# Hand-over of the activation slots at the end of phase 1: slot order of the x groups, early loading of x1, and the split of the query weight

A Trainium2 kernel in raw Bass, reviewed for correctness before it was run.

## The reference

~~~python
import numpy as np
import jax
import jax.numpy as jnp
def _softmax(x, axis=-1):
    return jax.nn.softmax(x, axis=axis)
def _gelu(x):
    return jax.nn.gelu(x, approximate=True)
def _silu(x):
    return jax.nn.silu(x)
def _sigmoid(x):
    return jax.nn.sigmoid(x)
def _layernorm(x, axis=-1, eps=1e-05):
    m = jnp.mean(x, axis=axis, keepdims=True)
    v = jnp.var(x, axis=axis, keepdims=True)
    return (x - m) / jnp.sqrt(v + eps)
def _scatter_add(tgt, idx, src, axis=0):
    return tgt.at[idx].add(src)
def _segment_sum(src, seg, n):
    return jax.ops.segment_sum(src, seg, n)
kernel_name = 'mk_decoder_preln_d1_seqx_r2_3ebc81'
def setup_inputs(seed: int=0):
    np.random.seed(seed)
    _w = jnp.asarray
    def _rec_inputs():
        import jax
        import jax.numpy as jnp
        _rk = jax.random.key(seed)
        x = -0.0002928 + 1 * jax.random.normal(jax.random.fold_in(_rk, 1), (4, 2048, 512), jnp.float32)
        _lenS = 2048 - jax.random.randint(jax.random.fold_in(_rk, 7), (4,), 0, max(1, 2048 // 4) + 1, jnp.int32)
        _lenS2 = 77 - jax.random.randint(jax.random.fold_in(_rk, 8), (4,), 0, max(1, 77 // 4) + 1, jnp.int32)
        _ctx_1024P = jax.random.normal(jax.random.fold_in(_rk, 11), (4, 16, 512), jnp.float32)
        _ctx_1024c = jax.random.dirichlet(jax.random.fold_in(_rk, 511), 0.3 * jnp.ones((16,), jnp.float32), (4, 77))
        _ctx_1024t = jnp.einsum('bsk,bkd->bsd', _ctx_1024c, _ctx_1024P)
        _ctx_1024t = _ctx_1024t * jax.lax.rsqrt(jnp.mean(jnp.square(_ctx_1024t)) + 1e-12) * 0.953939
        ctx_1024 = 4.13588e-05 + 0.999923 * (_ctx_1024t + 0.3 * jax.random.normal(jax.random.fold_in(_rk, 611), (4, 77, 512), jnp.float32))
        return (x, ctx_1024)
    x, ctx_1024 = _rec_inputs()
    def _L0_attn_setup():
        import math
        import jax, jax.numpy as jnp
        import numpy as np
        from numpy.linalg import eigh
        H_STATE = 64
        N_FEAT = 512
        P_BLOCKS = N_FEAT // H_STATE
        DT_MIN, DT_MAX = (0.001, 0.1)
        def make_DPLR_HiPPO(N):
            Pv = np.sqrt(1 + 2 * np.arange(N))
            A = Pv[:, None] * Pv[None, :]
            A = -(np.tril(A) - np.diag(np.arange(N)))
            Plr = np.sqrt(np.arange(N) + 0.5)
            S = A + Plr[:, None] * Plr[None, :]
            S_diag = np.diagonal(S)
            Lambda_real = np.mean(S_diag) * np.ones_like(S_diag)
            Lambda_imag, V = eigh(S * -1j)
            return (Lambda_real + 1j * Lambda_imag, V)
        key = jax.random.key(seed)
        k_x, k_dt = jax.random.split(key)
        T, B = (1024, 8)
        xs = jax.random.normal(k_x, (T, B, N_FEAT), dtype=jnp.float32)
        Lambda, V = make_DPLR_HiPPO(H_STATE)
        log_Lambda_real = jnp.log(-jnp.asarray(Lambda.real, dtype=jnp.float32))
        Lambda_imag = jnp.asarray(Lambda.imag, dtype=jnp.float32)
        V = jnp.asarray(V, dtype=jnp.complex64)
        Vinv = jnp.conj(V).T
        log_dt = jax.random.uniform(k_dt, (H_STATE,), dtype=jnp.float32) * (math.log(DT_MAX) - math.log(DT_MIN) + math.log(DT_MIN))
        return {'xs': xs, 'log_dt': log_dt, 'log_Lambda_real': log_Lambda_real, 'Lambda_imag': Lambda_imag, 'V': V, 'Vinv': Vinv}
    _L0_attn_all = _L0_attn_setup()
    _L0_attn_in = {k: v for k, v in _L0_attn_all.items() if k in ('log_dt', 'log_Lambda_real', 'Lambda_imag', 'V', 'Vinv')}
    del _L0_attn_all
    def _L0_xattn_setup():
        import jax, jax.numpy as jnp
        import numpy as np
        D_MODEL = 512
        N_HEADS = 16
        D_HEAD = D_MODEL // N_HEADS
        key = jax.random.key(seed)
        ks = jax.random.split(key, 6)
        query = jax.random.normal(ks[0], (2, 1024, D_MODEL), dtype=jnp.float32)
        context = jax.random.normal(ks[1], (2, 2048, D_MODEL), dtype=jnp.float32)
        s = 1.0 / np.sqrt(D_MODEL)
        Wq = jax.random.normal(ks[2], (D_MODEL, D_MODEL), dtype=jnp.float32) * s
        Wk = jax.random.normal(ks[3], (D_MODEL, D_MODEL), dtype=jnp.float32) * s
        Wv = jax.random.normal(ks[4], (D_MODEL, D_MODEL), dtype=jnp.float32) * s
        Wo = jax.random.normal(ks[5], (D_MODEL, D_MODEL), dtype=jnp.float32) * s
        return {'query': query, 'context': context, 'Wq': Wq, 'Wk': Wk, 'Wv': Wv, 'Wo': Wo}
    _L0_xattn_all = _L0_xattn_setup()
    _L0_xattn_in = {k: v for k, v in _L0_xattn_all.items() if k in ('Wq', 'Wk', 'Wv', 'Wo')}
    del _L0_xattn_all
    def _L0_ffn_setup():
        import jax, jax.numpy as jnp
        import numpy as np
        D_MODEL = 512
        EXPANSION = 4
        D_HIDDEN = D_MODEL * EXPANSION
        NUM_STAGES = int(np.log2(D_HIDDEN))
        def butterfly(y, weights, dim):
            lead = y.shape[:-1]
            for stage in range(weights.shape[0]):
                s = 2 ** stage
                nb = dim // (2 * s)
                yr = y.reshape(*lead, nb, 2, s)
                a = yr[..., 0, :]
                b = yr[..., 1, :]
                w = weights[stage].reshape(nb, s, 2, 2)
                na = w[..., 0, 0] * a + w[..., 0, 1] * b
                nb2 = w[..., 1, 0] * a + w[..., 1, 1] * b
                y = jnp.stack([na, nb2], axis=-2).reshape(*lead, dim)
            return y
        key = jax.random.key(seed)
        ks = jax.random.split(key, 6)
        B, S = (4, 1024)
        x = jax.random.normal(ks[0], (B, S, D_MODEL), jnp.float32)
        W_exp = jax.random.normal(ks[1], (D_MODEL, D_HIDDEN), jnp.float32) * 0.02
        b_exp = jnp.zeros((D_HIDDEN,), jnp.float32)
        up_weights = jax.random.normal(ks[2], (NUM_STAGES, D_HIDDEN // 2, 2, 2), jnp.float32) * 0.02
        up_bias = jnp.zeros((D_HIDDEN,), jnp.float32)
        down_weights = jax.random.normal(ks[3], (NUM_STAGES, D_HIDDEN // 2, 2, 2), jnp.float32) * 0.02
        W_con = jax.random.normal(ks[4], (D_HIDDEN, D_MODEL), jnp.float32) * 0.02
        b_con = jnp.zeros((D_MODEL,), jnp.float32)
        down_bias = jnp.zeros((D_MODEL,), jnp.float32)
        return dict(x=x, W_exp=W_exp, b_exp=b_exp, up_weights=up_weights, up_bias=up_bias, down_weights=down_weights, W_con=W_con, b_con=b_con, down_bias=down_bias)
    _L0_ffn_all = _L0_ffn_setup()
    _L0_ffn_in = {k: v for k, v in _L0_ffn_all.items() if k in ('W_exp', 'b_exp', 'up_weights', 'up_bias', 'down_weights', 'W_con', 'b_con', 'down_bias')}
    del _L0_ffn_all
    return {'x': x, 'ctx_1024': ctx_1024, 'L0_attn_log_dt': _L0_attn_in['log_dt'], 'L0_attn_log_Lambda_real': _L0_attn_in['log_Lambda_real'], 'L0_attn_Lambda_imag': _L0_attn_in['Lambda_imag'], 'L0_attn_V': _L0_attn_in['V'], 'L0_attn_Vinv': _L0_attn_in['Vinv'], 'L0_xattn_Wq': _L0_xattn_in['Wq'], 'L0_xattn_Wk': _L0_xattn_in['Wk'], 'L0_xattn_Wv': _L0_xattn_in['Wv'], 'L0_xattn_Wo': _L0_xattn_in['Wo'], 'L0_ffn_W_exp': _L0_ffn_in['W_exp'], 'L0_ffn_b_exp': _L0_ffn_in['b_exp'], 'L0_ffn_up_weights': _L0_ffn_in['up_weights'], 'L0_ffn_up_bias': _L0_ffn_in['up_bias'], 'L0_ffn_down_weights': _L0_ffn_in['down_weights'], 'L0_ffn_W_con': _L0_ffn_in['W_con'], 'L0_ffn_b_con': _L0_ffn_in['b_con'], 'L0_ffn_down_bias': _L0_ffn_in['down_bias']}
def reference(x, ctx_1024, L0_attn_log_dt, L0_attn_log_Lambda_real, L0_attn_Lambda_imag, L0_attn_V, L0_attn_Vinv, L0_xattn_Wq, L0_xattn_Wk, L0_xattn_Wv, L0_xattn_Wo, L0_ffn_W_exp, L0_ffn_b_exp, L0_ffn_up_weights, L0_ffn_up_bias, L0_ffn_down_weights, L0_ffn_W_con, L0_ffn_b_con, L0_ffn_down_bias):
    import jax
    import jax.numpy as jnp
    def _L0_attn_ref(xs, log_dt, log_Lambda_real, Lambda_imag, V, Vinv):
        import math
        import jax, jax.numpy as jnp
        import numpy as np
        from numpy.linalg import eigh
        H_STATE = 64
        N_FEAT = 512
        P_BLOCKS = N_FEAT // H_STATE
        DT_MIN, DT_MAX = (0.001, 0.1)
        def make_DPLR_HiPPO(N):
            Pv = np.sqrt(1 + 2 * np.arange(N))
            A = Pv[:, None] * Pv[None, :]
            A = -(np.tril(A) - np.diag(np.arange(N)))
            Plr = np.sqrt(np.arange(N) + 0.5)
            S = A + Plr[:, None] * Plr[None, :]
            S_diag = np.diagonal(S)
            Lambda_real = np.mean(S_diag) * np.ones_like(S_diag)
            Lambda_imag, V = eigh(S * -1j)
            return (Lambda_real + 1j * Lambda_imag, V)
        T, B = (xs.shape[0], xs.shape[1])
        shape = xs.shape
        x = xs.reshape(T, B, P_BLOCKS, H_STATE).astype(jnp.complex64)
        dt = jnp.exp(log_dt)
        Lambda_real = -jnp.exp(log_Lambda_real)
        A = jnp.exp((Lambda_real + 1j * Lambda_imag) * dt)
        Vinv_dt = Vinv * dt[:, None]
        u = jnp.einsum('hk,tbpk->tbph', Vinv_dt, x)
        def step(z, u_t):
            y = A * z + u_t
            z_new = jnp.einsum('hk,bpk->bph', V, y)
            return (z_new, z_new)
        z0 = jnp.zeros((B, P_BLOCKS, H_STATE), dtype=jnp.complex64)
        _, ys = jax.lax.scan(step, z0, u)
        return 2.0 * ys.real.reshape(shape)
    def _L0_xattn_ref(query, context, Wq, Wk, Wv, Wo):
        import jax, jax.numpy as jnp
        import numpy as np
        D_MODEL = 512
        N_HEADS = 16
        D_HEAD = D_MODEL // N_HEADS
        B, T_q, D = query.shape
        T_c = context.shape[1]
        Q = (query @ Wq.T).reshape(B, T_q, N_HEADS, D_HEAD)
        K = (context @ Wk.T).reshape(B, T_c, N_HEADS, D_HEAD)
        V = (context @ Wv.T).reshape(B, T_c, N_HEADS, D_HEAD)
        scale = jnp.sqrt(jnp.asarray(D_HEAD, dtype=query.dtype))
        scores = jnp.einsum('bqhd,bkhd->bhqk', Q, K) / scale
        attn = jax.nn.softmax(scores, axis=-1)
        out = jnp.einsum('bhqk,bkhd->bqhd', attn, V).reshape(B, T_q, D)
        return out @ Wo.T
    def _L0_ffn_ref(x, W_exp, b_exp, up_weights, up_bias, down_weights, W_con, b_con, down_bias):
        import jax, jax.numpy as jnp
        import numpy as np
        D_MODEL = 512
        EXPANSION = 4
        D_HIDDEN = D_MODEL * EXPANSION
        NUM_STAGES = int(np.log2(D_HIDDEN))
        def butterfly(y, weights, dim):
            lead = y.shape[:-1]
            for stage in range(weights.shape[0]):
                s = 2 ** stage
                nb = dim // (2 * s)
                yr = y.reshape(*lead, nb, 2, s)
                a = yr[..., 0, :]
                b = yr[..., 1, :]
                w = weights[stage].reshape(nb, s, 2, 2)
                na = w[..., 0, 0] * a + w[..., 0, 1] * b
                nb2 = w[..., 1, 0] * a + w[..., 1, 1] * b
                y = jnp.stack([na, nb2], axis=-2).reshape(*lead, dim)
            return y
        h = jnp.einsum('bsd,dh->bsh', x, W_exp) + b_exp
        h = butterfly(h, up_weights, D_HIDDEN)
        h = jax.nn.gelu(h + up_bias, approximate=False)
        h = butterfly(h, down_weights, D_HIDDEN)
        y = jnp.einsum('bsh,hd->bsd', h, W_con) + b_con
        return y + down_bias
    x = x + _L0_attn_ref(_layernorm(x, axis=-1), L0_attn_log_dt, L0_attn_log_Lambda_real, L0_attn_Lambda_imag, L0_attn_V, L0_attn_Vinv)
    x = x + _L0_xattn_ref(_layernorm(x, axis=-1), ctx_1024, L0_xattn_Wq, L0_xattn_Wk, L0_xattn_Wv, L0_xattn_Wo)
    x = x + _L0_ffn_ref(_layernorm(x, axis=-1), L0_ffn_W_exp, L0_ffn_b_exp, L0_ffn_up_weights, L0_ffn_up_bias, L0_ffn_down_weights, L0_ffn_W_con, L0_ffn_b_con, L0_ffn_down_bias)
    return x
_drawn_inputs = setup_inputs
def setup_inputs(seed=0):
    import zlib
    import numpy as np
    out = dict(_drawn_inputs(seed))
    spreads = {'L0_attn_log_Lambda_real': (-0.6931471824645996, 0.6),
     'L0_ffn_b_exp': (0.0, 0.1),
     'L0_ffn_up_bias': (0.0, 0.1),
     'L0_ffn_b_con': (0.0, 0.1),
     'L0_ffn_down_bias': (0.0, 0.1)}
    factors = {}
    for name, (base, spread) in spreads.items():
        noise = np.random.default_rng([zlib.crc32(name.encode()), seed]).standard_normal(out[name].shape)
        drawn = base * np.exp(spread * noise) if base else spread * noise
        out[name] = jnp.asarray(drawn.astype(out[name].dtype))
    for name, factor in factors.items():
        out[name] = (out[name] * factor).astype(out[name].dtype)
    return out
~~~

## The kernel before

This version passed the check below.

Parts that the change does not touch are left out, as marked.

~~~python
import concourse.bass as bass
from concourse import mybir
from contextlib import ExitStack
import math
def decoder_layer(nc, x, ctxT, log_dt, log_re, lam_im, vt, vinv, wqT, wkT, wvT, woT, wexpT, bexp, upbias,
                  lo_up, lo_dn, hi_up, hi_dn, wcon, bcon, dbias, ident_in, out):
    F32, F32R, I32 = mybir.dt.float32, mybir.dt.float32r, mybir.dt.int32
    ALU = mybir.AluOpType
    ACT = mybir.ActivationFunctionType
    AX = mybir.AxisListType
    P = 128
    NB, S, D = x.shape
    HS = vt.shape[0]
    L = ctxT.shape[2] // x.shape[0]
    HID = wexpT.shape[0]
    NH = 16
    HD = D // NH
    KC = D // P
    HPC = P // HD
    CK = HPC * L
    LP = L + L % 2
    KT = CK - 2 * P
    KB = P // 2
    KU = KB + 2
    CKP = 2 * P + KU
    VW = [2 * HD, HPC * HD, HPC * HD]
    V_AT = [0, VW[0], VW[0] + VW[1], sum(VW)]
    assert 2 * L <= P + L and 2 * P < CK <= 2 * P + KB
    MC = HID // P
    LOS = 7
    HIS = 4
    LOW = lo_up.shape[1]
    GT = 512
    LG = P // MC
    XS = 5
    STAGES = 8
    T = GT // P
    NG = NB * S // GT
    GB = S // GT
    EPS = 1e-5
    SCALE = 1.0 / math.sqrt(HD)
    MAGIC = 1.5 * 2.0 ** 23
    C1, C2 = 6.28125, 0.001934051513671875
    C3 = 2 * math.pi - C1 - C2
    PI_CLAMP = 3.1415925
    LN2_HI, LN2_LO = 0.693145751953125, 1.428606765330187e-06
    EXP_SERIES = [1.0 / math.factorial(k) for k in range(7, 0, -1)]
    EXP_MAX = 87.0
    x_g = x.rearrange("t (g p) d -> g p t d", p=P)
    x1_d = nc.dram_tensor("x1_scratch", [NB * S, D], F32).ap()
    x2_d = nc.dram_tensor("x2_scratch", [NB * S, D], F32).ap()
    x1_st = x1_d.rearrange("(t g p) d -> g p t d", t=NB, p=P)
    x1_ld = x1_d.rearrange("(g t p) d -> g p t d", t=T, p=P)
    x2_g = x2_d.rearrange("(g t p) d -> g p t d", t=T, p=P)
    out_g = out.rearrange("b s d -> (b s) d").rearrange("(g t p) d -> g p t d", t=T, p=P)
    kt_d = nc.dram_tensor("kt_scratch", [2, P, KC, NB * L], F32).ap()
    VT = -(-NB * L // P)
    v_rows = [min(P, NB * L - P * i) for i in range(VT)]
    v_d = nc.dram_tensor("v_scratch", [2, NB * L, D], F32).ap()
    wl_d = nc.dram_tensor("wlow_scratch", [HID, D], F32).ap()
    wh_d = nc.dram_tensor("whigh_scratch", [HID, D], F32).ap()
    wu_d = nc.dram_tensor("wu_scratch", [MC, P, D], F32).ap()
    wd_d = nc.dram_tensor("wd_scratch", [MC, P, D], F32).ap()
    b_d = [nc.dram_tensor(n, [4, D], F32).ap() for n in ("blow_scratch", "bhigh_scratch")]
    PROD, HC, HW = 7, MC // 2, D // 2
    UNITS = HC * PROD
    NP = NG // 2
    WB, RING, GR = 2, 7, 4
    wup_d = nc.dram_tensor("wup_scratch", [P, UNITS, 2, HW], F32).ap()
    wdn_d = nc.dram_tensor("wdn_scratch", [P, UNITS, 2, HW], F32).ap()
    raw = lambda a: a.bitcast(F32)
    rows = lambda w: w.rearrange("(k p) n -> p k n", p=P)
    base = -(-nc.sbuf_base // 64) * 64
# ... lines 74 to 98 left out
    r1 = Region(after_keep)
    xa = r1.put("xa", [P, XS, T, D], F32)
    wa_at = r1.at
    xu = r1.put("xu", [P, MC, D], F32)
# ... lines 103 to 160 left out
    r2 = Region(after_keep)
    x1 = r2.put("x1", [P, 4, T, D], F32)
    free_first = r2.at
    wqh = r2.put("wqh", [P, KC, D], F32R)
    wq_raw = nc.alloc_sbuf_tensor_at("wq_raw", [P, KC, D], F32, offset=r2.at)
    wql = r2.put("wql", [P, KC, D], F32R)
    xn2 = r2.put("xn2", [P, T, D], F32)
    xt2h = r2.put("xt2h", [P, KC, GT], F32R)
# ... lines 169 to 199 left out
    X = r3.put("X", [P, 2 * T, D], F32)
# ... lines 201 to 212 left out
    U = nc.alloc_sbuf_tensor_at("U", [P, 4, GT], F32, offset=after_keep + 4 * T * D)
# ... lines 214 to 230 left out
    G = [[nc.alloc_sbuf_tensor_at(f"G{q}_{c}", [P, GT], F32, offset=places[4 * c + q]) for c in range(HC)] for q in range(4)]
# ... lines 232 to 235 left out
    with ExitStack() as ctx:
        def sem(name):
            return ctx.enter_context(nc.semaphore(name))
        ps = ctx.enter_context(nc.psum_tensor("ps", [P, 8, 512], F32))
# ... lines 240 to 256 left out
        stage_out = [sem(f"stage_out{i}") for i in range(STAGES)]
        x_loaded, x1_stored = [sem(f"x_loaded{i}") for i in range(XS)], sem("x1_stored")
        ln_step, ln_var, ln_pow, ln_ready = sem("ln_step"), sem("ln_var"), sem("ln_pow"), sem("ln_ready")
        half_ready, xn1_ready = sem("half_ready"), sem("xn1_ready")
        t1_done, hi1_done, lo1_done = sem("t1_done"), sem("hi1_done"), sem("lo1_done")
        s5_done, x1_ready = sem("s5_done"), sem("x1_ready")
        x1_loaded, x2_stored = sem("x1_loaded"), sem("x2_stored")
        wq_loaded, wq_hi, wq_lo = sem("wq_loaded"), sem("wq_hi"), sem("wq_lo")
        wo_loaded, wo_hi, wo_lo = sem("wo_loaded"), sem("wo_hi"), sem("wo_lo")
        k_zero, v_zero, k_loaded, v_loaded = sem("k_zero"), sem("v_zero"), sem("k_loaded"), sem("v_loaded")
# ... lines 267 to 286 left out
        LN_STEPS = 4
        HB = 2
        P_SLOT = {2: 0, 3: 4, 0: 14, 1: 21}
        O_SLOT = {2: 3, 3: 7, 0: 18, 1: 20}
        X_SLOT = (9, 11, 17, 19)
        V_SLOT = (8, 10, 12, 13)
        Q_SLOT = 24
        FIRST_X, FIRST_Q = (8, 10, 11, 12), (17, 20, 24, 27)
        x_slot = lambda g, c: X_SLOT[c] if g else FIRST_X[c]
        q_slot = lambda g, o: Q_SLOT + o if g else FIRST_Q[o]
        SLOTS, HI_SLOTS = 28, 24
# ... lines 298 to 316 left out
        SPLIT_ORDER = (B11, T3, T2, B21, B22, T4, T1)
        FIRST_ORDER = (B11, B21, T3, T2, T1, T4, B22)
        MIX_BEFORE = {B11: 0, B21: 0, B22: 0, T3: 1, T2: 2, T4: 3, T1: 4}
        X_SOURCE = {B11: 0, T2: 0, T1: 0, T3: 1, T4: 1, B21: 2, B22: 3}
        UP_BANK = {A11: 0, S2: 1, S3: 2, A12: 0, S1: 3, A22: 2, S4: 3}
        DN_BANK = {A11: 0, S2: 2, S3: 4, A12: 0, S1: 2, A22: 4, S4: 2}
        UP_SUMS = SUM_U2, SUM_U3, SUM_22, SUM_21, SUM_12 = range(5)
        GELU_11, GELU_22, GELU_21, GELU_12 = range(4)
        DN_SUMS = DN_U2, DN_U3, DN_11, DN_22, DN_21, DN_12 = range(6)
        TURN_AT = 12
        FIRST_TURN = 0, 1, 4, 5, 2, 3, 6, 7
        X_MIX_AT = 24, 28, 32, 37
        X_HI_AT = 25, 27, 30, 33, 35, 38, 40
        X_LO_AT = 26, 30, 34, 39, 42, 46, 48
        DN_AT = 29, 35, 40, 44, 51, 55
# ... lines 332 to 340 left out
        x_split = lambda p, o: PROD * p + (SPLIT_ORDER if p else FIRST_ORDER).index(o) + 1
        def after(eng, s, n):
            if not (isinstance(n, int) and n == 0):
                eng.wait_ge(s, n)
# ... lines 345 to 349 left out
                ins.then_inc(self.s, 1)
                if meanwhile:
                    meanwhile()
                self.eng.wait_ge(self.s, self.n)
        class Slots:
            def __init__(self, s, per):
                self.s, self.per, self.last = s, per, per - 1
            def start(self):
                self.last -= self.per
            def done(self, ins, n):
                ins.then_inc(self.s, n - self.last)
                self.last = n
        def attn_loop(eng, body):
            inside = lambda g: lambda d: 0 <= g + d < NG
            for g in range(NG + 2):
                body(g, inside(g))
        pieces = []
        for h in range(HPC):
            r = 0
            while r < L:
                c, at = divmod(h * L + r, P)
                n = min(L - r, P - at)
                pieces += [(h, r, n, c, at)] + [(h, r, n, c, at + KB)] * (c == 2)
                r += n
        assert [(h, c) for h, _, _, c, _ in pieces] == [(0, 0), (1, 0), (1, 1), (2, 1), (3, 1), (3, 2), (3, 2)]
        def split3(pe, bank, parts, first=True, last=True, go_on=False):
            n = 3 * len(parts)
            i = 0
            for ah, al, bh, bl in parts:
                for a, b in ((ah, bh), (ah, bl), (al, bh)):
                    mm = pe.matmul(bank, a, b, start=first and i == 0, stop=last and i == n - 1, skip_group_check=go_on)
                    i += 1
            return mm
        LU, BL, DH, UH, BH, DL = 0, MC, MC + 4, 2 * MC + 4, 3 * MC + 4, 3 * MC + 8
        YG_AT, XG_AT, YD_AT = 3, 6, 10
        PIECES = 4 * MC + 8
        PER_GROUP = [0, 0, 6, 6, 5, 5, 5, 5, 5, 5, 5, 5, 5, 5, 5, 5]
        assert sum(PER_GROUP) == PIECES and len(PER_GROUP) == NG
        VALUES_AT = (0, 2), (1, 0), (1, 2)
        stage_turns = lambda n, i: 16 * ((n - i + STAGES - 1) // STAGES)
        xslot = lambda g: (g + 3) % XS
        x_turns = lambda g: 16 * (g // XS + 1)
        group_end = lambda g: sum(PER_GROUP[:g + 1])
        def pieces_at(g, c):
            first, m = group_end(g) - PER_GROUP[g], PER_GROUP[g]
            return range(first + (m * c + 3) // KC, first + (m * c + m + 3) // KC)
        def stored(sp, s, g):
            sp.wait_ge(s, (g + 1) * 16)
        block = ctx.enter_context(nc.Block())
        @block.sync
        def _(sp):
            for k, v in enumerate((log_dt, log_re, lam_im)):
                sp.dma_start(sm[:, k:k + 1], v).then_inc(s5_loaded, 16)
            sp.dma_start(vt_s[:, :, :], vt).then_inc(s5_loaded, 16)
            sp.dma_start(vi_s[:, :, :], vinv).then_inc(s5_loaded, 16)
            def load_x(g):
                sp.dma_start(xa[:, xslot(g), :, :], x_g[g]).then_inc(x_loaded[xslot(g)], 16)
            load_x(0)
            sp.dma_start(ident[:, :], ident_in).then_inc(ident_loaded, 16)
            sp.dma_start(cT[:, :, :], ctxT).then_inc(kctx_loaded, 16)
            sp.dma_start(wk[:, :, :], rows(wkT)).then_inc(kctx_loaded, 16)
            load_x(1)
            sp.dma_start(wgu[:, :], lo_up).then_inc(lo_loaded[0], 16)
            sp.dma_start(wv[:, :, :], rows(wvT)).then_inc(wv_loaded, 16)
            load_x(2)
            by_row = lambda w: w.rearrange("q s k e -> q (s k e)").unsqueeze(0).broadcast_to([MC, P, HIS * (MC // 2) * 4])
            wexp_v = wexpT.rearrange("(c p) n -> p c n", p=P)
            def load_xu(q):
                sp.dma_start(xu[:, 4 * q:4 * q + 4, :], wexp_v[:, 4 * q:4 * q + 4, :]).then_inc(xu_loaded[q], 16)
            load_x(3)
            sp.dma_start(wgd[:, :], lo_dn).then_inc(lo_loaded[1], 16)
            load_xu(0)
            load_x(4)
            load_xu(1)
            sp.wait_ge(kv_lo, KC)
            sp.dma_start(kt_d[0], raw(kth[:, :, :])).then_inc(kt_stored, 16)
            sp.dma_start(kt_d[1], raw(ktl[:, :, :])).then_inc(kt_stored, 16)
            sp.dma_start(hw[1][:, :, :, :, :, :], by_row(hi_dn)).then_inc(hw_loaded[1], 16)
            sp.dma_start(be[:, :], bexp).then_inc(bias_loaded, 16)
            sp.dma_start(ubg[:, :], upbias.rearrange("(l j) c -> c l j", j=MC), allow_slow_non_contiguous=True).then_inc(bias_loaded, 16)
            sp.wait_ge(kt_stored, 32)
            load_xu(2)
            load_xu(3)
            def store_v():
                sp.wait_ge(kv_lo, KC + VT)
                for hl, t in ((0, vsh), (1, vsl)):
                    full = NB * L // P
                    sp.dma_start(v_d[hl, 0:full * P].rearrange("(i p) n -> p i n", p=P), raw(t[:, 0:full, :])).then_inc(v_stored, 16)
                    sp.dma_start(v_d[hl, full * P:], raw(t[0:v_rows[full], full, :])).then_inc(v_stored, 16)
                sp.dma_start(hw[0][:, :, :, :, :, :], by_row(hi_up)).then_inc(hw_loaded[0], 16)
            def load_k(b):
                for hl, t in ((0, kh), (1, kl)):
                    sp.dma_start(raw(t[:, b % 2, :, 0:L]), kt_d[hl, :, :, b * L:(b + 1) * L]).then_inc(k_loaded, 16)
            def load_v(b):
                for hl, t in ((0, vh), (1, vl)):
                    for h, r, n, c, at in pieces:
                        to = V_AT[c] + h * HD
                        src = v_d[hl, b * L + r:b * L + r + n, :].rearrange("k (f n) -> k f n", f=KC)
                        sp.dma_start(raw(t[at:at + n, :, to:to + HD]),
                                     src[:, :, h * HD:(h + 1) * HD]).then_inc(v_loaded, 16)
            def load_x1(g):
                sp.wait_ge(x1_loaded, g * 16)
                sp.dma_start(x1[:, g % 4, :, :], x1_ld[g]).then_inc(x1_loaded, 16)
            def piece_out(n):
                sp.wait_ge(piece_act, n + 1)
# ... lines 455 to 465 left out
                else:
                    sp.dma_start(wd_d.rearrange("j (c l) n -> c l j n", c=MC)[n - DL], src[:, :]).then_inc(out, 16)
            def staged(n):
                for i, out in enumerate(stage_out):
                    sp.wait_ge(out, stage_turns(n, i))
            def bias_rows(n):
                if n == DH + 3:
                    staged(DH)
                    sp.dma_start(bg[:, :], b_d[0].rearrange("a (q j) -> (a q) j", j=MC)).then_inc(bg_loaded, 16)
                elif n == DL + 3:
                    staged(DL)
                    sp.dma_start(ubs[:, :], b_d[1].rearrange("a (q p) -> p (a q)", p=P), allow_slow_non_contiguous=True).then_inc(ubs_loaded, 16)
            def quarter(g):
                if YG_AT <= g < YG_AT + 4:
                    q = g - YG_AT
                    sp.wait_ge(piece_pe, LU + 4 * q + 4)
                    w = wcon.rearrange("(p j) n -> p j n", j=MC)
                    sp.dma_start(yg[:, 4 * q:4 * q + 4, :], w[:, 4 * q:4 * q + 4, :]).then_inc(yg_loaded[q], 16)
                if XG_AT <= g < XG_AT + 4:
                    q = g - XG_AT
                    staged(BL)
                    sp.wait_ge(v_stored, 64)
                    by_group = wl_d.rearrange("(p j) n -> p j n", j=MC)
                    sp.dma_start(xg[:, 4 * q:4 * q + 4, :], by_group[:, 4 * q:4 * q + 4, :]).then_inc(xg_loaded[q], 16)
                if YD_AT <= g < YD_AT + 4:
                    q = g - YD_AT
                    staged(UH)
                    sp.wait_ge(piece_pe, UH + 4 * q + 4)
                    by_chunk = wh_d.rearrange("(c p) n -> p c n", p=P)
                    sp.dma_start(yd[:, 4 * q:4 * q + 4, :], by_chunk[:, 4 * q:4 * q + 4, :]).then_inc(yd_loaded[q], 16)
            for g in range(NG):
                for c in range(KC):
                    for n in pieces_at(g, c):
                        piece_out(n)
                        bias_rows(n)
                    if g == 2 and c == 0:
                        store_v()
                    if c == 0:
                        quarter(g)
                    if c == 1:
                        if g:
                            stored(sp, x1_stored, g - 1)
                        if g and g + 4 < NG:
                            load_x(g + 4)
                        n = g - (NG - 3)
                        if n in (0, 1):
                            after(sp, x1_loaded, n * 16)
                            sp.dma_start(x1[:, n, :, :], x1_ld[n]).then_inc(x1_loaded, 16)
                sp.wait_ge(x1_ready, KC * g + KC)
                sp.dma_start(x1_st[g], xa[:, xslot(g), :, :]).then_inc(x1_stored, 16)
                if g == NG - 3:
                    sp.wait_ge(k_zero, 1)
                    load_k(0)
                if g == 11:
                    sp.wait_ge(piece_pe, UH)
                    sp.dma_start(wq_raw[:, :, :], rows(wqT)).then_inc(wq_loaded, 16)
            stored(sp, x1_stored, NG - 1)
            load_x1(2)
            sp.wait_ge(v_zero, 1)
            load_v(0)
            sp.wait_ge(k_zero, 2)
            sp.wait_ge(k_loaded, 32)
            load_k(1)
            load_x1(3)
            def store_x2(g):
                sp.wait_ge(dve_slot, SLOTS * g + o_slot(g, 3) + 1)
                sp.dma_start(x2_g[g - 2], x1[:, (g + 2) % 4, :, :]).then_inc(x2_stored, 16)
                sp.wait_ge(x2_stored, (g - 1) * 16)
            def turn(g):
                sp.wait_ge(x1_loaded, g * 16 + 32)
                store_x2(g)
                sp.dma_start(x1[:, (g + 2) % 4, :, :], x1_ld[g + 2]).then_inc(x1_loaded, 16)
            def load_wc(n):
                for i, out in enumerate(stage_out):
                    sp.wait_ge(out, stage_turns(PIECES, i))
                after(sp, wc_stored, 32 * n)
                d, c = (wu_d, n) if n < HC else (wd_d, n - HC)
                first, second = (wc_s[:, 0:3:2], wc_s[:, 3:6:2]) if n < HC else (wc_s[:, 0:4:3], wc_s[:, 2:6:3])
                for to, m in ((first, c), (second, c + HC)):
                    sp.dma_start(to, d[m].rearrange("p (a n) -> p a n", a=2)).then_inc(wc_loaded, 16)
            def store_wc(n):
                sp.wait_ge(wc_lo, 2 * n + 2)
                if n < HC:
                    to = wup_d[:, PROD * n:PROD * (n + 1)]
                else:
                    to = wdn_d.rearrange("p (j k) h n -> p j k h n", k=HC)[:, :, n - HC]
                sp.dma_start(to[:, :, 0], raw(wc_h[:, :, :])).then_inc(wc_stored, 16)
                sp.dma_start(to[:, :, 1], wc_s[:, :, :]).then_inc(wc_stored, 16)
            load_wc(0)
# ... lines 555 to 571 left out
            def load_ring(n):
                p, b = divmod(n, UNITS)
                d, b = (wup_d, b) if b < UNITS // 2 else (wdn_d, b - UNITS // 2)
                if n >= RING:
                    sp.wait_ge(unit_done, WB * (n - RING) + WB)
                sp.dma_start(raw(ring[:, n % RING]), d[:, WB * b:WB * (b + 1)]).then_inc(w_loaded[n % RING], 16)
            store_wc(NG - 3)
            load_wc(NG - 2)
# ... lines 580 to 627 left out
        def _(pool):
# ... lines 629 to 648 left out
            def rsqrt(n, read, count):
                after(pool, read, count)
                pool.wait_ge(half_ready, 1)
                pool.wait_ge(ln_var, n + 1)
# ... lines 653 to 796 left out
        def _(act):
            A = nc.scalar.activation
# ... lines 799 to 808 left out
            def apply1(g, tiles=range(T)):
                act.wait_ge(ln_ready, g + 1)
                after(act, t1_done, KC * g)
                for t in tiles:
                    pairs = xn1[:, t // 2 * 2 * D:(t // 2 + 1) * 2 * D].rearrange("p (b t n) -> p t b n", t=2, n=HS)
                    A(pairs[:, t % 2], xa[:, xslot(g), t, :].rearrange("p (b n) -> p b n", n=HS), ACT.Identity,
                      bias=nmr[:, t:t + 1], scale=rstd[:, t:t + 1]).then_inc(xn1_ready, 1)
            def hi1_piece(g, c):
# ... lines 817 to 830 left out
                    apply1(0, range(2 * k - 4, 2 * k - 2))
                act.wait_ge(s5_pe, k + 1)
                if k < NB - 1:
                    act.wait_ge(s5_dve, 4 + k)
                for h in range(min(2, NB - k)):
                    half = slice(h * HS, (h + 1) * HS)
                    hi = A(rh[half, (k + h) * HS:(k + h + 1) * HS], ps[half, k, 0:HS], ACT.Copy, scale=2.0)
                hi.then_inc(r_hi, 1)
            for c in range(KC):
                hi1_piece(0, c)
            key_hi(0)
            key_hi(1)
            apply1(1)
            key_hi(2)
            key_hi(3)
            def piece_back(n):
                act.wait_ge(piece_pe, n + 1)
                bank = ps[:, 6 + n % 2, :]
                after(act, stage_out[n % STAGES], 16 * (n // STAGES))
                rows = 1 if BL <= n < DH or BH <= n < DL else P
                ins = A(stage[n % STAGES][0:rows, :], bank[0:rows], ACT.Copy)
                ins.then_inc(piece_act, 1)
            def apply2(g):
                act.wait_ge(ln_ready, NG + g + 1)
                apply(x1[:, g % 4], xn2, xn2_ready)
            def hi_pre(out, n):
                act.wait_ge(pre_pe, n + 1)
                A(out, ps[:, n % KC, :], ACT.Copy).then_inc(pre_hi, 1)
            for g in range(NG):
                for c in range(KC):
                    for d in {0: (0, 1), 1: (2, 3)}.get(c, ()):
                        if g + 1 < NG:
                            hi1_piece(g + 1, d)
                    if c > 1 and g + 2 < NG:
                        apply1(g + 2, range(2 * c - 4, 2 * c - 2))
                    if (g, c) in VALUES_AT:
                        value_hi(VALUES_AT.index((g, c)))
                    if g == 2 and c == 0:
                        act.wait_ge(tup_ready, 1)
                        act.wait_ge(tdn_ready, 1)
                    if g == NG - 2 and c == 1:
                        act.wait_ge(wq_loaded, 16)
                        act.wait_ge(x1_stored, 16 * (NG - 4))
                        A(wqh[:, :, :], wq_raw[:, :, :], ACT.Copy, scale=SCALE).then_inc(wq_hi, 1)
                    if g == NG - 1 and c == 2:
                        apply2(0)
                    for n in pieces_at(g, c):
                        piece_back(n)
                    if g == NG - 1 and c == 2:
                        for o in range(KC):
                            hi_pre(xt2h[:, o, :], o)
            for c in range(KC):
                hi_pre(woh[:, c, :], KC + c)
                if c == 1:
                    apply2(1)
            def apply3(g, a=0, b=T):
                act.wait_ge(ln_ready, 2 * NG + g + 1)
                xs = X[:, g % 2 * T:(g % 2 + 1) * T]
                for t in range(a, b):
                    ins = apply_tile(xs, xs, t)
                if b == T:
                    ins.then_inc(xn3_ready, 1)
            def raw_x(p, i, bank, to=None):
                act.wait_ge(x3_pe, 8 * p + i + 1)
                if p:
                    act.wait_ge(t1_mixed, HC * (p - 1) + i + 1)
                to = i if to is None else to
                A(rawx[:, to // 2, to % 2, :], ps[:, bank, :], ACT.Copy).then_inc(x3_raw, 1)
            def hi_x3(p, o):
                act.wait_ge(x3_raw, 8 * p + (8 if p or o not in (B11, B21) else 4))
                after(act, x3_mix, 4 * p + MIX_BEFORE[o])
                A(xth[o][:, :, :], rawx[:, X_SOURCE[o]], ACT.Copy).then_inc(x3_hi, 1)
            def high_weights(n):
                act.wait_ge(wc_ready, n + 1)
                A(wc_h[:, :, :], wc_s[:, :, :], ACT.Copy).then_inc(wc_hi, 1)
            def load_table(func):
                act.wait_ge(half_ready, 1)
                A(unused[:, :], mhalf[:, 0:1], func)
            load_table(ACT.Exp)
            his = Slots(act_hi, HI_SLOTS)
            def attn_act(g, has):
                his.start()
                def hi(out, n):
# ... lines 914 to 1039 left out
            for p in range(NP):
                more = p < NP - 1
                for c in range(HC):
# ... lines 1043 to 1045 left out
                    elif c:
                        after(act, x_last, p)
                    else:
                        after(act, x_added, 2 * p)
                    A(U[:, 2 - 2 * (c % 2)], ps[:, 4 * (c % 2) + UP_BANK[A11], :], ACT.Copy).then_inc(first_copied, 1)
                    act.wait_ge(unit_done, up_unit(p, c, A12))
# ... lines 1052 to 1077 left out
        def _(dve):
            V = nc.vector
            col = lambda k: sm[:, k:k + 1]
            link = Link(dve, ln_step)
            def exp(k, w, to):
                x, n, r, p, two = (sm[:, j:j + w] for j in (k, 20, 22, 24, 26))
                link(V.tensor_scalar(x, x, EXP_MAX, -EXP_MAX, ALU.min, ALU.max))
                link(V.tensor_scalar(n, x, 1.0 / math.log(2.0), MAGIC, ALU.mult, ALU.add))
                link(V.tensor_scalar(n, n, MAGIC, None, ALU.subtract))
                V.tensor_scalar(two.bitcast(I32), n, 127.0, 2.0 ** 23, ALU.add, ALU.mult)
                link(V.scalar_tensor_tensor(r, n, -LN2_HI, x, ALU.mult, ALU.add))
# ... lines 1089 to 1096 left out
            link(V.tensor_scalar(col(8), col(7), 1.0 / (2 * math.pi), MAGIC, ALU.mult, ALU.add))
            link(V.tensor_scalar(col(8), col(8), MAGIC, None, ALU.subtract))
            link(V.scalar_tensor_tensor(col(9), col(8), -C1, col(7), ALU.mult, ALU.add))
            link(V.scalar_tensor_tensor(col(10), col(8), -C2, col(9), ALU.mult, ALU.add))
# ... lines 1101 to 1126 left out
            def moments(n, others=(None,) * 4):
# ... lines 1128 to 1130 left out
                dve.wait_ge(ln_step, setup_steps + LN_STEPS * n + 1)
                after(dve, ln_ready, n)
                V.tensor_tensor(msum[:, :], st[:, :, 1], st[:, :, 4], ALU.add)
                V.tensor_tensor(nsq[:, :], st[:, :, 1], st[:, :, 4], ALU.subtract)
                link(V.tensor_tensor(sq[:, :], st[:, :, 2], st[:, :, 5], ALU.add), others[1])
                V.tensor_scalar(nmean[:, :], msum[:, :], -0.5, None, ALU.mult)
# ... lines 1137 to 1142 left out
            def stats1(g, *others):
                dve.wait_ge(x_loaded[xslot(g)], x_turns(g) if xslot(g) in [xslot(o) for o in range(g)] else 16)
                stats(g, xa[:, xslot(g)], *others)
            def bit_masks():
                dve.wait_ge(ident_loaded, 16)
# ... lines 1148 to 1152 left out
                ins.then_inc(bits_step, 1)
            sub = lambda o, a, b: V.tensor_tensor(o, a, b.bitcast(F32), ALU.subtract)
            def key_lo(f):
                dve.wait_ge(kv_hi, f + 1)
# ... lines 1157 to 1167 left out
            for k in range(NB):
                dve.wait_ge(r_hi, k + 1)
                for h in range(min(2, NB - k)):
                    half = slice(h * HS, (h + 1) * HS)
                    cols = slice((k + h) * HS, (k + h + 1) * HS)
                    lo = V.scalar_tensor_tensor(rl[half, cols], ps[half, k, 0:HS], 2.0,
                                                rh[half, cols].bitcast(F32), ALU.mult, ALU.subtract)
                lo.then_inc(r_lo, 1)
            def lo1_piece(g, c):
# ... lines 1177 to 1181 left out
            stats1(2)
            key_lo(2)
            key_lo(3)
            def spread2(g, tiles):
                if tiles[0] == 0:
                    dve.wait_ge(x1_loaded, 16 * g + 16)
                ins = spread(x1[:, g % 4], tiles)
                if tiles[-1] == T - 1:
                    ins.then_inc(ln_step, 1)
            def moments2(g):
                moments(NG + g)
            def lo_pre(out, hi, n):
                dve.wait_ge(pre_hi, n + 1)
                sub(out, ps[:, n % KC, :], hi).then_inc(pre_lo, 1)
            for g in range(NG):
                lows = [lambda c=c: lo1_piece(g + 1, c) for c in range(KC)] if g + 1 < NG else []
                if 0 < g < NG - 2:
                    stats1(g + 2, [lows[0], lows[1], None, None])
                    lows = lows[2:]
                elif g == NG - 2:
                    lows[0]()
                    lows[1]()
                    lows = lows[2:]
                for c in range(KC):
                    n = KC * g + c
                    if g == NG - 1 and c == KC - 1:
                        for o in range(KC):
                            lo_pre(xt2l[:, o, :], xt2h[:, o, :], o)
                    dve.wait_ge(s5_done, n + 1)
                    xs = xa[:, xslot(g), :, c * P:(c + 1) * P].rearrange("p t (b n) -> p b t n", b=2)
                    V.tensor_tensor(xs, xs, ps[:, 4 + n % 2, :].rearrange("p (b t n) -> p b t n", b=2, t=T), ALU.add).then_inc(x1_ready, 1)
                    if c == (0 if g else 1):
                        for low in lows:
                            low()
                    if (g, c + 1) in VALUES_AT:
                        value_lo(VALUES_AT.index((g, c + 1)))
                    if g == 1 and c == 0:
                        value_lo(1)
                    if g == 1 and c == 2:
                        bit_masks()
                if g == NG - 2:
                    dve.wait_ge(wq_hi, 1)
                    V.scalar_tensor_tensor(wql[:, :, :], wq_raw[:, :, :], SCALE, raw(wqh[:, :, :]), ALU.mult, ALU.subtract).then_inc(wq_lo, 1)
                    spread2(0, range(T))
                    moments2(0)
            spread2(1, range(T))
            moments2(1)
            for c in range(KC):
                lo_pre(wol[:, c, :], woh[:, c, :], KC + c)
            def spread3(g):
                dve.wait_ge(x2_loaded[g % 2], 16 * (g // 2) + 16)
                spread(X[:, g % 2 * T:(g % 2 + 1) * T], range(T)).then_inc(ln_step, 1)
            def mix_weights(n):
                link = Link(dve, wc_step, 2 * n)
                two = lambda o, a, b, op: V.tensor_tensor(wc_s[:, o], wc_s[:, a], wc_s[:, b], op)
                dve.wait_ge(wc_loaded, 32 * (n + 1))
                link(two(S1, S3, A22, ALU.add))
                two(S3, A11, S3, ALU.subtract)
                link(two(S2, S1, A11, ALU.subtract))
                two(S4, A12, S2, ALU.subtract)
                V.tensor_scalar(wc_s[:, A22], wc_s[:, A22], -1.0, None, ALU.mult).then_inc(wc_ready, 1)
            def low_weights(n, part):
                dve.wait_ge(wc_hi, n + 1)
                ops = slice(0, 4) if part == 0 else slice(4, PROD)
                sub(wc_s[:, ops], wc_s[:, ops], wc_h[:, ops]).then_inc(wc_lo, 1)
            def mix_x(p, i):
                rx = lambda o, a, b, op: V.tensor_tensor(rawx[:, o], rawx[:, a], rawx[:, b], op).then_inc(x3_mix, 1)
                dve.wait_ge(x3_raw, 8 * p + 8)
                if i == 0:
                    rx(1, 3, 1, ALU.subtract)
                    return
                dve.wait_ge(x3_mix, 4 * p + i)
                dve.wait_ge(x3_lo, x_split(p, (B11, T3, T2)[i - 1]))
                if i == 1:
                    rx(0, 1, 0, ALU.add)
                elif i == 2:
                    rx(1, 0, 2, ALU.subtract)
                else:
                    rx(0, 3, 0, ALU.subtract)
            def lo_x3(p, o):
                dve.wait_ge(x3_hi, x_split(p, o))
                sub(xtl[o][:, :, :], rawx[:, X_SOURCE[o]], xth[o][:, :, :]).then_inc(x3_lo, 1)
            los = Slots(dve_slot, SLOTS)
            def attn_dve(g, has):
# ... lines 1266 to 1293 left out
                def residual(t, d):
                    if has(d):
                        dve.wait_ge(pe_slot, SLOTS * g + o_slot(g, t) + 1)
                        xs = x1[:, (g + d + 4) % 4, t, :]
                        los.done(V.tensor_tensor(xs, xs, ps[:, 4 + o_slot(g, t) % 4, :], ALU.add), o_slot(g, t))
                def shift(t):
# ... lines 1300 to 1308 left out
                    V.tensor_tensor(es[t % 2][:, :, 0:HB * L].rearrange("p f (h k) -> p h f k", k=L), sc[:, 0:HB],
                                    mx[:, 0:HB].unsqueeze(3).broadcast_to([P, HB, KC, L]), ALU.subtract).then_inc(e_ready, 1)
                def sums(t):
                    if not has(0):
# ... lines 1313 to 1487 left out
            def mix_g(p, c):
                dve.wait_ge(gelu_done, gelued(p, c, GELU_12))
                V.tensor_tensor(G[Q12][c][:, :], G[Q22][c][:, :], G[Q12][c][:, :], ALU.subtract).then_inc(mix_done, 1)
                dve.wait_ge(mix_done, mixed(p, c, T3))
                add(rawx[:, c // 2, c % 2, :], G[Q12][c][:, :], G[Q11][c][:, :]).then_inc(mix_done, 1)
            def mix_t1(p, c):
                dve.wait_ge(mix_done, mixed(p, c, T2))
                dve.wait_ge(g_lo, split(p, c))
                V.tensor_tensor(G[Q11][c][:, :], G[Q22][c][:, :], rawx[:, c // 2, c % 2, :], ALU.subtract).then_inc(t1_mixed, 1)
            def mix_t4(p, c, i):
                if i == 0:
                    dve.wait_ge(g_lo, split(p, HC * B21 + c))
                    V.tensor_tensor(G[Q21][c][:, :], G[Q22][c][:, :], G[Q21][c][:, :], ALU.subtract).then_inc(t4_half, 1)
                else:
                    dve.wait_ge(t4_half, HC * p + c + 1)
                    dve.wait_ge(t1_mixed, HC * p + c + 1)
                    V.tensor_tensor(G[Q21][c][:, :], G[Q21][c][:, :], G[Q11][c][:, :], ALU.subtract).then_inc(t4_mixed, 1)
            for p in range(NP):
                more = p < NP - 1
# ... lines 1507 to 1568 left out
        def _(pe):
# ... lines 1570 to 1594 left out
            U = (flat(ur2), flat(ui2), flat(un2))
# ... lines 1596 to 1618 left out
            def out1(g, c):
                n = KC * g + c
                after(pe, x1_ready, max(n - 1, 0))
                pe.wait_ge(lo1_done, n + 1)
                for b in range(2):
# ... lines 1624 to 1631 left out
            def piece(n):
                after(pe, piece_act, max(n - 1, 0))
                bank = ps[:, 6 + n % 2, :]
                if n < BL:
# ... lines 1636 to 1682 left out
            def query(bank, o):
                cols = slice(o * P, (o + 1) * P)
                return split3(pe, bank, [(wqh[:, k, cols], wql[:, k, cols], xt2h[:, k, :], xt2l[:, k, :]) for k in range(KC)])
            pe.wait_ge(ident_loaded, 16)
            pe.wait_ge(r_lo, NB)
            t1(0)
            keys(0, 2 * KC)
            for g in range(NG):
                if g and g + 1 < NG:
                    t1(g + 1)
                for c in range(KC):
# ... lines 1694 to 1709 left out
                    out1(g, c)
            pe.wait_ge(wq_lo, 1)
            pe.wait_ge(pre_lo, KC)
            for o in range(KC):
# ... lines 1714 to 1723 left out
            def attn_pe(g, has):
                slots.start()
                def bank(n):
# ... lines 1727 to 1729 left out
                    last = max(last, -1)
                    after(pe, dve_slot, last + 1)
                    return ps[:, 4 + n % 4, :]
                def scores(t):
# ... lines 1734 to 1744 left out
                    if t == 1 and g > 1:
                        pe.wait_ge(dve_slot, SLOTS * g)
                    after(pe, e_ready, T * g + t)
                    after(pe, exp_ps, T * g + t)
                    tok = slice(t * P, (t + 1) * P)
                    b = (g // GB) % 2
# ... lines 1751 to 1951 left out
def kernel(**inputs):
# ... lines 1953 to 1989 left out
    for name, a in arrays.items():
        feed[f"in_{name}"] = a
        aps.append(nc.dram_tensor(f"in_{name}", a.shape, mybir.dt.from_np(a.dtype), kind="ExternalInput").ap())
    out = nc.dram_tensor("out_x", arrays["x"].shape, mybir.dt.float32, kind="ExternalOutput").ap()
# ... lines 1994 to 1997 left out
~~~

## The change

The five slots of `xa` share their bytes with the four slots of `x1` and with `wqh`. The change permutes `xslot`, so that slot 0 has its last use in group 11, slot 4 in group 12, and slots 1, 2 and 3 in groups 13, 14 and 15. The first `x1` load can then go out one group earlier, at group 12. The split of the query weight moves to group 15, behind the store of group 12, and the second `x1` load follows the store of group 13. SP no longer stops for each store in the last groups, only where a freed slot is needed.

~~~diff
--- before.py
+++ after.py
@@ -386,9 +386,9 @@
         PER_GROUP = [0, 0, 6, 6, 5, 5, 5, 5, 5, 5, 5, 5, 5, 5, 5, 5]
         assert sum(PER_GROUP) == PIECES and len(PER_GROUP) == NG
         VALUES_AT = (0, 2), (1, 0), (1, 2)
         stage_turns = lambda n, i: 16 * ((n - i + STAGES - 1) // STAGES)
-        xslot = lambda g: (g + 3) % XS
+        xslot = lambda g: (3, 0, 4, 1, 2)[g % XS]
         x_turns = lambda g: 16 * (g // XS + 1)
         group_end = lambda g: sum(PER_GROUP[:g + 1])
         def pieces_at(g, c):
             first, m = group_end(g) - PER_GROUP[g], PER_GROUP[g]
@@ -502,16 +502,17 @@
                         store_v()
                     if c == 0:
                         quarter(g)
                     if c == 1:
-                        if g:
+                        if 0 < g <= NG - 4:
                             stored(sp, x1_stored, g - 1)
                         if g and g + 4 < NG:
                             load_x(g + 4)
-                        n = g - (NG - 3)
-                        if n in (0, 1):
-                            after(sp, x1_loaded, n * 16)
-                            sp.dma_start(x1[:, n, :, :], x1_ld[n]).then_inc(x1_loaded, 16)
+                        if g == NG - 4:
+                            sp.dma_start(x1[:, 0, :, :], x1_ld[0]).then_inc(x1_loaded, 16)
+                if g == NG - 1:
+                    stored(sp, x1_stored, NG - 3)
+                    load_x1(1)
                 sp.wait_ge(x1_ready, KC * g + KC)
                 sp.dma_start(x1_st[g], xa[:, xslot(g), :, :]).then_inc(x1_stored, 16)
                 if g == NG - 3:
                     sp.wait_ge(k_zero, 1)
@@ -867,11 +868,11 @@
                         value_hi(VALUES_AT.index((g, c)))
                     if g == 2 and c == 0:
                         act.wait_ge(tup_ready, 1)
                         act.wait_ge(tdn_ready, 1)
-                    if g == NG - 2 and c == 1:
+                    if g == NG - 1 and c == 0:
                         act.wait_ge(wq_loaded, 16)
-                        act.wait_ge(x1_stored, 16 * (NG - 4))
+                        act.wait_ge(x1_stored, 16 * (NG - 3))
                         A(wqh[:, :, :], wq_raw[:, :, :], ACT.Copy, scale=SCALE).then_inc(wq_hi, 1)
                     if g == NG - 1 and c == 2:
                         apply2(0)
                     for n in pieces_at(g, c):
@@ -1218,11 +1219,12 @@
                     if g == 1 and c == 0:
                         value_lo(1)
                     if g == 1 and c == 2:
                         bit_masks()
+                    if g == NG - 1 and c == 0:
+                        dve.wait_ge(wq_hi, 1)
+                        V.scalar_tensor_tensor(wql[:, :, :], wq_raw[:, :, :], SCALE, raw(wqh[:, :, :]), ALU.mult, ALU.subtract).then_inc(wq_lo, 1)
                 if g == NG - 2:
-                    dve.wait_ge(wq_hi, 1)
-                    V.scalar_tensor_tensor(wql[:, :, :], wq_raw[:, :, :], SCALE, raw(wqh[:, :, :]), ALU.mult, ALU.subtract).then_inc(wq_lo, 1)
                     spread2(0, range(T))
                     moments2(0)
             spread2(1, range(T))
             moments2(1)
~~~

## The check

The check is the build for the chip, then a run in the instruction-level simulator with its race detector on. The run must end, and the outputs must be finite and agree with the reference within bounds. The ways it can end:

A. it passes
B. a data race: two accesses to the same memory (SBUF, PSUM or DRAM) that nothing orders, a PSUM bank conflict among them
C. a semaphore race: a wait that different increments can meet, or an increment or clear that is not ordered with a wait and can change what the wait sees
D. deadlock or hang: instructions wait on each other for ever, whether the build finds the cycle, the simulator stops, or the run times out
E. NaN or inf turns up in an output or on the way
F. wrong values: finite, but they differ from the reference by more than the check allows
G. a read of memory that was never written or still holds another tile's data, or an access out of bounds
H. the build refuses the kernel: no space, an operand or instruction that the hardware rules do not allow, or a check of the builder such as low-precision accumulation
I. the chip stops the program with an error

## The review, before the run

Sizes: NG = 16, KC = 4, XS = 5. One slot is T·D·4 = 8 KiB. `x1` covers `xa` slots 0 to 3, and `wqh` covers slot 4.

**Slot map.** `(3, 0, 4, 1, 2)[g % XS]` is a permutation, so group g+4 still takes the slot of group g-1. `load_x(g + 4)` runs only for g = 1 to 11, each time behind `stored(sp, x1_stored, g - 1)`. `x_turns` still counts one load per slot in every five groups. The first five loads go to five different slots. Safe.

**Last users.** Slot 0 ends with group 11, slot 4 with 12, slot 1 with 13, slot 2 with 14 and slot 3 with 15.
- `x1[:, 0]` loads at g = 12 behind `stored(…, 11)`, which is 192.
- `wqh` is written behind 208, meant as store 12.
- `x1[:, 1]` loads behind 224, meant as store 13.
- `x1[:, 2]` and `x1[:, 3]` load behind 256.

The thresholds name the right groups. The DRAM rows are also right: `x1_ld[0]` needs stores 0 to 3 and `x1_ld[1]` needs stores 4 to 7.

**x1_loaded.** `load_x1(1)` waits for 16 before it adds, and `load_x1(2)` waits for 32. One load is in flight at a time. Safe.

**Deadlock.** DVE waits for `wq_hi` at (15, 0). ACT gives it at (15, 0) after `wq_loaded` and `x1_stored`, and neither needs a later DVE step. `spread2(0)` at g = 14 needs only the load of g = 12. `spread2(1)` stands after the DVE loop, and SP issues its load after the pieces of group 15, which do not need it. PE waits for `wq_lo` only after its loop. No cycle found.

**Query weight.** `wq_raw` and `wql` share bytes. DVE overwrites them in place after `wq_hi`, as before. Numerics are unchanged.

**x1_stored: the least trusted place.** Before the change, `if g: stored(sp, x1_stored, g - 1)` ran in every group, so SP saw each store complete before it issued the next. A value of 16·k could only mean stores 0 to k-1. Now the wait is `if 0 < g <= NG - 4`, so the last one is at g = 12, for store 11 (192).

After that SP issues store 12 at the end of group 12, store 13 at the end of 13 and store 14 at the end of 14. Each is gated only by `sp.wait_ge(x1_ready, KC * g + KC)`. In the SP code shown, nothing between them waits for `x1_stored`; `quarter`, the pieces and `load_k(0)` use other semaphores.

Up to 48 increments can therefore be outstanding on top of 192 when two waits look at intermediate values:
- ACT, `act.wait_ge(x1_stored, 16 * (NG - 3))`, is 208. One store's worth is enough, and it may come from store 12, 13 or 14.
- SP, `stored(sp, x1_stored, NG - 3)`, is 224. Stores 12 and 13 meet it, and so do 12 and 14 or 13 and 14.

Issuing all three from SP does not help. The Trainium skill's "DMA: Bandwidth & Descriptors" page says completion is not FIFO per issuing engine. It also says that two DMAs in flight on one semaphore let early engine completions of the later one fill the earlier one's count.

If the count is met this way, ACT writes `wqh` over slot 4 while store 12 may still read it. The data hazard follows from the ambiguous wait.

The rest of the kernel avoids this pattern: one semaphore per slot for `x_loaded`, `stage_out` and `w_loaded`, and `sp.wait_ge(k_loaded, 32)` before `load_k(1)`. The wait that was removed served the same purpose. The remaining doubt is whether the detector treats DMAs of one queue as ordered, and whether it names the semaphore or the bytes first.

Chances: A 14%, B 9%, C 71%, D 2%, E 0.5%, F 1%, G 1%, H 1%, I 0.5%.

Forecast: C.

## The result

The version failed with a semaphore race.

~~~text
SemaphoreRace: Activation (I-3426) waits for semaphore $160 x1_stored >= 208, which can be met by SP (I-507) (incremented it to 208) and also by SP (I-538) (incremented it to 224): on hardware the wait may pass after either.
~~~

## The repair

A later version passed the same check. Against the failing version:

~~~diff
--- before.py
+++ after.py
@@ -503,23 +503,24 @@
                     if c == 0:
                         quarter(g)
                     if c == 1:
                         if 0 < g <= NG - 4:
                             stored(sp, x1_stored, g - 1)
                         if g and g + 4 < NG:
                             load_x(g + 4)
                         if g == NG - 4:
                             sp.dma_start(x1[:, 0, :, :], x1_ld[0]).then_inc(x1_loaded, 16)
-                if g == NG - 1:
-                    stored(sp, x1_stored, NG - 3)
-                    load_x1(1)
+                if g > NG - 4:
+                    stored(sp, x1_stored, g - 1)
                 sp.wait_ge(x1_ready, KC * g + KC)
                 sp.dma_start(x1_st[g], xa[:, xslot(g), :, :]).then_inc(x1_stored, 16)
+                if g == NG - 2:
+                    load_x1(1)
                 if g == NG - 3:
                     sp.wait_ge(k_zero, 1)
                     load_k(0)
                 if g == 11:
                     sp.wait_ge(piece_pe, UH)
                     sp.dma_start(wq_raw[:, :, :], rows(wqT)).then_inc(wq_loaded, 16)
             stored(sp, x1_stored, NG - 1)
             load_x1(2)
             sp.wait_ge(v_zero, 1)
~~~

## Why

**What the values mean.** Every store of `xa` ends in `.then_inc(x1_stored, 16)`, so store k, counting from group 0, is meant to bring the semaphore to 16·(k + 1). The wait in the message is `act.wait_ge(x1_stored, 16 * (NG - 3))`. With NG = 16 that is 208, the value meant for store 12. It stands in ACT's trip g = 15, c = 0, ahead of the write of `wqh`. The two increments named, to 208 and to 224, fit stores 12 and 13 by this count.

**How the order was lost.** In the version before, SP ran `if g: stored(sp, x1_stored, g - 1)` in every group. No store was issued before the previous one had completed, so a value of 16·k could only mean that stores 0 to k - 1 had landed.

The change made the guard `if 0 < g <= NG - 4:`. Its last trip is g = 12, where SP waits for 192, which is store 11. From there SP runs as follows:
- End of group 12: wait for `x1_ready` 52, issue store 12.
- End of group 13: wait for `x1_ready` 56, issue store 13.
- End of group 14: wait for `x1_ready` 60, issue store 14.
- Group 15: wait for 224, then `load_x1(1)`, then store 15.

`x1_ready` counts DVE's additions and says nothing of an earlier store. Store 13 can therefore be in flight beside store 12, and ACT's wait for 208 can pass on either one's increments. That is what the tool reports. The thresholds themselves name the right groups; what is lost is the order of the increments behind them.

SP's own `stored(sp, x1_stored, NG - 3)` at group 15 has the same weakness. It asks for 224 with stores 12, 13 and 14 all issued.

**What the repair does.** The curing lines are `if g > NG - 4:` and `stored(sp, x1_stored, g - 1)`, placed ahead of the last three stores. SP waits for 208 before store 13, for 224 before store 14 and for 240 before store 15. Together with the wait at c = 1 for groups 1 to 12, each store again completes before the next is issued. A value of 208 or more then implies that store 12 has finished reading slot 4, so `wqh` may be written there. This is a real cure, because the missing order itself is put back.

The old block at `g == NG - 1` goes. Its value 224 is now awaited at g = 14, before store 14 exists, so only store 13 can be the one that completes it.

Moving `load_x1(1)` to just after store 14 is placement. The wait for 224 stands ahead of it, and slot 1 had its last use in group 13. Left in group 15 behind the new waits, the load would be equally ordered (not run). The slot permutation and the later weight split were kept unchanged in the passing version, so they are not the fault.

**Not settled.** The message names ACT's wait alone. Whether the detector would next have named SP's wait for 224, or a race over the bytes of slot 4 or slot 1, is not shown. Nor is it shown why store 14 is absent from the message.

## On a chip

It could do harm: the Trainium skill's "DMA: Bandwidth & Descriptors" page says completion is not FIFO per issuing engine, and that early engine completions of a later DMA can fill an earlier one's count on a shared semaphore, with stale data observed on trn2. By the code, ACT could then write `wqh` over slot 4 while store 12 still reads it, and wrong values could reach `x1_d`. This needs store 12 to be still unfinished when store 13 is issued a group later, and no timing shown says how likely that is.

## The review in hindsight

The review forecast C and named the wait that the tool reported. The deciding step was to ask of the removed wait what else it had been doing: "A value of 16·k could only mean stores 0 to k-1." It then found that the last such wait falls at g = 12 and listed the stores issued afterwards with only `x1_ready` in front of them. Checking that 208 and 224 named the right groups did not end the matter, because it went on to ask which increments could make up those values.

It left open whether the detector orders DMAs of one queue. The message settles that for this pair: two stores that SP issues in sequence are not taken as ordered. Its second suspect, SP's wait for 224, is not named in the message, though the repair also removes that ambiguity. No real flaw shows in the rest.

## What to carry to other kernels

When a change removes or narrows a wait, look for other waits on the same semaphore, in any engine, that relied on it to keep the increments in sequence. For a threshold below the total of all issued increments, check that no later DMA on that semaphore can be in flight before the DMA that the threshold stands for has completed. Issuing the DMAs from one engine in program order does not supply that. For such a threshold, wait for the DMAs that it counts before issuing the next on the same semaphore, or give each in-flight slot its own.
